# Input loads, the feature-major turn through DRAM, and the third tile's l3 turn

A Trainium2 kernel in raw Bass, reviewed for correctness before it was run.

## The reference

~~~python
import numpy as np
import jax
import jax.numpy as jnp
def _softmax(x, axis=-1):
    return jax.nn.softmax(x, axis=axis)
def _gelu(x):
    return jax.nn.gelu(x, approximate=True)
def _silu(x):
    return jax.nn.silu(x)
def _sigmoid(x):
    return jax.nn.sigmoid(x)
def _layernorm(x, axis=-1, eps=1e-05):
    m = jnp.mean(x, axis=axis, keepdims=True)
    v = jnp.var(x, axis=axis, keepdims=True)
    return (x - m) / jnp.sqrt(v + eps)
def _scatter_add(tgt, idx, src, axis=0):
    return tgt.at[idx].add(src)
def _segment_sum(src, seg, n):
    return jax.ops.segment_sum(src, seg, n)
kernel_name = 'mk_sandwich_d1_jaxref_r8_631e5f'
def setup_inputs(seed: int=0):
    np.random.seed(seed)
    _w = jnp.asarray
    def _L0_attn_setup():
        import jax, jax.numpy as jnp
        import numpy as np
        B, N, E, HD = (4, 256, 256, 128)
        E2 = 2 * E
        EPS = 1e-06
        key = jax.random.key(seed)
        ks = jax.random.split(key, 7)
        s = 0.02
        return {'x': jax.random.normal(ks[0], (B, N, E), dtype=jnp.float32), 'Wq1': jax.random.normal(ks[1], (E, HD), dtype=jnp.float32) * s, 'Wq2': jax.random.normal(ks[2], (HD, E2), dtype=jnp.float32) * s, 'Wk1': jax.random.normal(ks[3], (E, HD), dtype=jnp.float32) * s, 'Wk2': jax.random.normal(ks[4], (HD, E2), dtype=jnp.float32) * s, 'Wv': jax.random.normal(ks[5], (E, E2), dtype=jnp.float32) * s, 'Wo': jax.random.normal(ks[6], (E2, E), dtype=jnp.float32) * s, 'norm_w': jnp.ones((E2,), dtype=jnp.float32)}
    _L0_attn_in = _L0_attn_setup()
    def _L0_ffn_setup():
        import jax, jax.numpy as jnp
        import numpy as np
        N_BLOCKS = 6
        DIM = 256
        HIDDEN = 4 * DIM
        LN_EPS = 1e-05
        W_SCALE = 0.02
        def _block(x, w1, b1, w2, b2):
            h = jax.nn.gelu(jnp.einsum('bsd,hd->bsh', x, w1) + b1, approximate=False)
            return jnp.einsum('bsh,dh->bsd', h, w2) + b2 + x
        def _layernorm(x, g, b):
            mu = jnp.mean(x, axis=-1, keepdims=True)
            var = jnp.mean(jnp.square(x - mu), axis=-1, keepdims=True)
            return (x - mu) * jax.lax.rsqrt(var + LN_EPS) * g + b
        key = jax.random.key(seed)
        ks = jax.random.split(key, 4)
        x = jax.random.normal(ks[0], (4, 256, DIM), dtype=jnp.float32)
        W1 = jax.random.normal(ks[1], (N_BLOCKS, HIDDEN, DIM), dtype=jnp.float32) * W_SCALE
        B1 = jnp.zeros((N_BLOCKS, HIDDEN), dtype=jnp.float32)
        W2 = jax.random.normal(ks[2], (N_BLOCKS, DIM, HIDDEN), dtype=jnp.float32) * W_SCALE
        B2 = jnp.zeros((N_BLOCKS, DIM), dtype=jnp.float32)
        LN_G = jnp.ones((N_BLOCKS - 1, DIM), dtype=jnp.float32)
        LN_B = jnp.zeros((N_BLOCKS - 1, DIM), dtype=jnp.float32)
        return {'x': x, 'W1': W1, 'B1': B1, 'W2': W2, 'B2': B2, 'LN_G': LN_G, 'LN_B': LN_B}
    _L0_ffn_in = _L0_ffn_setup()
    _d = {'L0_attn_x': _L0_attn_in['x'], 'L0_attn_Wq1': _L0_attn_in['Wq1'], 'L0_attn_Wq2': _L0_attn_in['Wq2'], 'L0_attn_Wk1': _L0_attn_in['Wk1'], 'L0_attn_Wk2': _L0_attn_in['Wk2'], 'L0_attn_Wv': _L0_attn_in['Wv'], 'L0_attn_Wo': _L0_attn_in['Wo'], 'L0_attn_norm_w': _L0_attn_in['norm_w'], 'L0_ffn_W1': _L0_ffn_in['W1'], 'L0_ffn_B1': _L0_ffn_in['B1'], 'L0_ffn_W2': _L0_ffn_in['W2'], 'L0_ffn_B2': _L0_ffn_in['B2'], 'L0_ffn_LN_G': _L0_ffn_in['LN_G'], 'L0_ffn_LN_B': _L0_ffn_in['LN_B']}
    _x0 = _d['L0_attn_x']
    _d['L0_attn_x'] = jax.random.normal(jax.random.fold_in(jax.random.key(seed), 1), (4, 512, 256), dtype=_x0.dtype)
    del _x0
    return _d
def reference(L0_attn_x, L0_attn_Wq1, L0_attn_Wq2, L0_attn_Wk1, L0_attn_Wk2, L0_attn_Wv, L0_attn_Wo, L0_attn_norm_w, L0_ffn_W1, L0_ffn_B1, L0_ffn_W2, L0_ffn_B2, L0_ffn_LN_G, L0_ffn_LN_B):
    def _L0_attn_ref(x, Wq1, Wq2, Wk1, Wk2, Wv, Wo, norm_w):
        import jax, jax.numpy as jnp
        import numpy as np
        B, N, E, HD = (4, 256, 256, 128)
        E2 = 2 * E
        EPS = 1e-06
        q = jax.nn.silu(x @ Wq1 @ Wq2)
        log_f_raw = x @ Wk1 @ Wk2
        v = x @ Wv
        f = jax.nn.sigmoid(log_f_raw)
        log_f = jax.nn.log_sigmoid(f)
        a = jnp.exp(log_f)
        k = 1.0 - a
        def combine(c1, c2):
            a1, b1 = c1
            a2, b2 = c2
            return (a1 * a2, a2 * b1 + b2)
        _, h = jax.lax.associative_scan(combine, (a, k * v), axis=1)
        out = q * h
        out = out * jax.lax.rsqrt(jnp.mean(out * out, axis=-1, keepdims=True) + EPS)
        out = out * norm_w
        return out @ Wo
    def _L0_ffn_ref(x, W1, B1, W2, B2, LN_G, LN_B):
        import jax, jax.numpy as jnp
        import numpy as np
        N_BLOCKS = 6
        DIM = 256
        HIDDEN = 4 * DIM
        LN_EPS = 1e-05
        W_SCALE = 0.02
        def _block(x, w1, b1, w2, b2):
            h = jax.nn.gelu(jnp.einsum('bsd,hd->bsh', x, w1) + b1, approximate=False)
            return jnp.einsum('bsh,dh->bsd', h, w2) + b2 + x
        def _layernorm(x, g, b):
            mu = jnp.mean(x, axis=-1, keepdims=True)
            var = jnp.mean(jnp.square(x - mu), axis=-1, keepdims=True)
            return (x - mu) * jax.lax.rsqrt(var + LN_EPS) * g + b
        for i in range(N_BLOCKS):
            x = _block(x, W1[i], B1[i], W2[i], B2[i])
            if i < N_BLOCKS - 1:
                x = _layernorm(x, LN_G[i], LN_B[i])
        return x
    x = L0_attn_x
    x = x + _layernorm(_L0_attn_ref(_layernorm(x, axis=-1), L0_attn_Wq1, L0_attn_Wq2, L0_attn_Wk1, L0_attn_Wk2, L0_attn_Wv, L0_attn_Wo, L0_attn_norm_w), axis=-1)
    x = x + _layernorm(_L0_ffn_ref(_layernorm(x, axis=-1), L0_ffn_W1, L0_ffn_B1, L0_ffn_W2, L0_ffn_B2, L0_ffn_LN_G, L0_ffn_LN_B), axis=-1)
    return x
_drawn_inputs = setup_inputs
def setup_inputs(seed=0):
    import zlib
    import numpy as np
    out = dict(_drawn_inputs(seed))
    spreads = {'L0_attn_norm_w': (1.0, 0.2),
     'L0_ffn_B1': (0.0, 0.1),
     'L0_ffn_B2': (0.0, 0.1),
     'L0_ffn_LN_G': (1.0, 0.2),
     'L0_ffn_LN_B': (0.0, 0.1)}
    factors = {'L0_attn_Wk1': 6.352, 'L0_attn_Wk2': 6.374}
    for name, (base, spread) in spreads.items():
        noise = np.random.default_rng([zlib.crc32(name.encode()), seed]).standard_normal(out[name].shape)
        drawn = base * np.exp(spread * noise) if base else spread * noise
        out[name] = jnp.asarray(drawn.astype(out[name].dtype))
    for name, factor in factors.items():
        out[name] = (out[name] * factor).astype(out[name].dtype)
    return out
~~~

## The kernel before

This version passed the check below.

Parts that the change does not touch are left out, as marked.

~~~python
import numpy as np
import concourse.bass as bass
from concourse import mybir
from contextlib import ExitStack
NT = 4
NB = 6
SPIN = 13
TAIL = 3
TOK = 512
LAG = 3
RING = 4
EARLY = 2
XR = 4
HR = 4
SR = 2
EPS_LN = 1e-5
EPS_RMS = 1e-6
A_AT = [0.0, 20.4, 55.5, 91.9]
A_LONG = [22.0, 31.5, 43.7, 43.1]
F_AT = 50.01
W_AT = 10.46
F_MIX = 5.97
F_STEP = 2.62
LASTS = {"sync": 0.45, "scalar": 0.62, "vector": 0.68, "gpsimd": 1.3, "tensor": 1.52,
         "_st": 0.41, "_mv": 0.16, "_nm": 0.6, "_rs": 1.05, "_ve": 0.22, "_ng": 0.22, "_nb": 0.22, "ms": 0.16,
         "turn": 0.6, "turned": 0.6, "zk": 0.84, "zq": 0.84, "rms": 0.6, "proj": 1.6, "ua": 1.07, "u": 0.62,
         "t1": 0.6, "t2": 0.72, "a": 0.73, "scan": 1.28, "olo": 0.69, "wp_lo": 1.32, "o": 0.68, "ssum": 1.36,
         "f_rs": 0.75, "f_nm": 0.41, "x1": 0.8, "ghi": 0.7, "gf": 0.66,
         "wp_hi": 1.06, "wv_hi": 1.06, "wo_hi": 1.06, "wq1_hi": 0.42, "wk1_hi": 0.42,
         "wq2_lo": 1.45, "wk2_lo": 1.45, "wv_lo": 2.4, "wo_lo": 2.4, "wq1_lo": 0.42, "wk1_lo": 0.8,
         "wo_scaled": 1.9, "wo_sum": 1.15, "wo_mean": 0.16, "bias": 0.23, "nw": 0.22,
         "sum1": 1.45, "sum2": 1.45, "mu": 0.27, "va": 0.27, "vae": 0.16, "rsd": 2.92, "nn": 0.74, "y": 0.74,
         "ft": 0.38, "pre": 0.4, "end": 0.52, "part": 0.52, "z_vs": 0.2, "z_ng": 0.2, "z_ct": 0.47, "z_rs": 0.55, "eps": 0.1, "fin0": 0.41, "fin1": 0.75,
         "mhalf": 0.1, "quarter": 0.1, "half": 0.1, "one": 0.06, "warm": 2.9, "gelu_in": 1.6, "idle_in": 0.53, "spin": 5.3, "up_a": 0.39, "up_z": 0.39, "up_b": 0.39, "up_c": 0.39, "up_d": 0.39, "up_e": 0.39}
FREE = {"sync": 0.0, "scalar": 0.11, "vector": 0.09, "gpsimd": 0.05, "tensor": 0.16}
HOP = 0.07
LAND = 2.1
RATE = 2.4e5
def arrange(queues, ring_free, slot_free, moved):
# ... lines 40 to 47 left out
    def kept(who):
        if who[0] != "mm1":
            return shut
        last = who[1] == 4 * NB - 1
# ... lines 52 to 56 left out
    def free(places, freed_by, but=()):
        found = None
        for i, who in enumerate(places):
            if i in but:
                continue
# ... lines 62 to 70 left out
    def start(e, o):
        t = clock[e]
        for w in o[2]:
# ... lines 74 to 76 left out
            elif w[0] == "ring":
# ... lines 78 to 80 left out
                t = max(t, f[0])
                if w[1][0] == "turn" and w[1][1:3] not in slot_of:
                    f = free(slots, slot_free)
                    if f is None:
                        return None
            elif w[0] == "slot":
                if w[1:] not in slot_of:
                    return None
            elif w[0] == "give":
                f = free(slots, slot_free)
                if f is None:
# ... lines 92 to 151 left out
def sandwich(nc, x, wq1, wk1, wq2, wk2, wv, wo, nw, w1, b1, w2, b2, lng, lnb, ident_in, out):
    f32 = mybir.dt.float32
    f32r = mybir.dt.float32r
    ALU = mybir.AluOpType
    ACT = mybir.ActivationFunctionType
    ctx = ExitStack()
    with ctx:
        def sb(name, shape, dt=f32):
            return ctx.enter_context(nc.sbuf_tensor(name, shape, dt))
        X = sb("X", [128, NT, 4, 256])
        R = sb("R", [128, NT, 4, 256])
        XH = sb("XH", [128, XR, 2, TOK], f32r)
        XL = sb("XL", [128, XR, 2, TOK], f32r)
        WH = sb("WH", [128, 2, 4096], f32r)
        WL = sb("WL", [128, 2, 4096], f32r)
        STG = sb("STG", [128, SR, 1024])
        HH = sb("HH", [128, HR, TOK], f32r)
        HL = sb("HL", [128, HR, TOK], f32r)
        BS = sb("BS", [128, NB * 2])
        LG = sb("LG", [128, NB * 2 - 2])
        LB = sb("LB", [128, NB * 2 - 2])
        SA = sb("SA", [128, TOK])
        TB = sb("TB", [128, TOK])
        MB = sb("MB", [128, 2, TOK])
# ... lines 176 to 179 left out
        MU = sb("MU", [128, 16])
        VS = sb("VS", [128, 16])
        VN = sb("VN", [128, 16])
        RN = sb("RN", [128, 16])
        FB = sb("FB", [128, TOK])
        AB = sb("AB", [128, 2, TOK])
        KB = sb("KB", [128, 2, TOK])
        QB = sb("QB", [128, 4, TOK])
        SB = sb("SB", [128, 4, TOK])
        UH = sb("UH", [128, 2, TOK], f32r)
        UL = sb("UL", [128, 2, TOK], f32r)
        OH = sb("OH", [128, 2, TOK], f32r)
        OL = sb("OL", [128, 2, TOK], f32r)
        B1 = sb("B1", [128, NB * 8])
        NW = sb("NW", [128, 4])
        ID = sb("ID", [128, 128])
        ONE = sb("ONE", [128, 1])
        WARM = sb("WARM", [128, 1])
        QU = sb("QU", [128, 1])
        MH = sb("MH", [128, 16])
        ST = sb("ST", [128, NT, 4, 6])
        MV = sb("MV", [128, NT, 4, 2])
        VE = sb("VE", [128, NT, 4])
        RS = sb("RS", [128, NT, 4])
        MS = sb("MS", [128, NT, 4])
        NM = sb("NM", [128, NT, 4])
        NBS = sb("NBS", [128, NT, 4])
        HALF = sb("HALF", [128, 1])
        EPS = sb("EPS", [128, 1])
        BK = [ctx.enter_context(nc.psum_tensor(f"BK{i}", [128, TOK], f32)) for i in range(8)]
        PA = [BK[6], BK[7]]
        ACC = [[BK[4], BK[5]], [BK[6], BK[7]]]
        TURNS = nc.dram_tensor("turns", (3, TOK, 256), f32, kind="Internal").ap()
        FEATS = nc.dram_tensor("feats", (2, 2, 32, 2048), f32, kind="Internal").ap()
        SUMS = nc.dram_tensor("sums", (4 * NB, 2, 128, 16), f32, kind="Internal").ap()
        queues = {e: [] for e in ("sync", "scalar", "vector", "gpsimd", "tensor")}
        sems, place = {}, {}
        ring_free, slot_free = {}, {}
        bank_of, slot_of, moved = {}, {}, {}
        def op(engine, key, waits, emit, done=None, step=1):
            queues[engine].append((key, len(queues[engine]), waits, emit, done, step))
        def product(key, waits, emit, done, freed):
            ring_free[done] = freed
            op("tensor", key, [*waits, ("ring", done)], lambda e: emit(e, bank_of[done]), done)
        def load(key, dst, src, name, waits=(), engine="sync"):
            moved[name] = 4 * int(np.prod(dst.shape))
            op(engine, key, waits, lambda e: e.dma_start(dst, src), name, 16)
        AW = {"q1": 0, "k1": 256, "q2": 512, "k2": 1024, "v": 1536, "o": 2560}
        raw = {"q1": R[:, 3, 0, :], "k1": R[:, 3, 1, :],
               "q2": R[:, 3, 2:4, :].rearrange("p a n -> p (a n)"),
               "k2": R[:, 2, 0:2, :].rearrange("p a n -> p (a n)"),
               "v": R[:, 1, :, :].rearrange("p a n -> p (a n)"),
               "o": STG[:, 0, :]}
        size = {"q1": 256, "k1": 256, "q2": 512, "k2": 512, "v": 1024, "o": 1024}
        srcs = {"q1": wq1, "k1": wk1, "q2": wq2, "k2": wk2, "v": wv, "o": wo}
        for c in range(4):
            for h, queue in enumerate(("sync", "scalar")):
                rows = slice(64 * h, 64 * h + 64)
                load(-100 + 0.5 * c, X[rows, 0, c, :], x[0][rows, c, :], (f"ldx0{c}{queue}",), engine=queue)
        for w, key in (("q1", -97), ("k1", -96), ("q2", -93), ("k2", -92), ("v", -91)):
            load(key, raw[w], srcs[w], ("ldw_" + w,))
        load(-97.5, ID[:, :], ident_in, ("ldid",), engine="scalar")
        for t in range(1, NT):
            load(-80 + t, X[:, t, :, :], x[t], (f"ldx{t}",))
        load(-85, NW[:, :], nw, ("ldnw",))
        load(-84, raw["o"], srcs["o"], ("ldw_o",))
        load(-70, B1[:, :], b1, ("ldb1",))
        load(-69, BS[:, :], b2, ("ldb2",))
        load(-68, LG[:, :], lng, ("ldlg",))
        load(-67, LB[:, :], lnb, ("ldlb",))
        op("vector", -100, [], lambda e: e.memset(ONE[:, :], 1.0), ("one",))
        op("gpsimd", -100, [], lambda e: e.memset(MH[:, :], -0.5), ("mhalf",))
        op("gpsimd", -99, [], lambda e: e.memset(QU[:, :], 0.25), ("quarter",))
        op("gpsimd", 60, [], lambda e: e.memset(EPS[:, :], EPS_LN), ("eps",))
# ... lines 254 to 269 left out
        for w, key in (("q1", -60), ("k1", -11.5), ("q2", -12.6), ("k2", -12.4), ("v", -12.2)):
            a, early = AW[w], w in ("q1", "k1")
            split(-59 if w == "k1" else key, raw[w], WH[:, 1, a:a + size[w]], WL[:, 1, a:a + size[w]], "w" + w, [("ldw_" + w,)],
                  hi_waits=[("after", ("xhi", "l1", 0, 1))] if w in ("k2", "v") else [],
                  lo_waits=[("f_nm", c) for c in range(4)] + ([("after", ("xlo", "l1", 0, 1))] if w == "k1" else []), lo_engine="vector" if early else "gpsimd")
        op("gpsimd", -2, [("ldw_o",), ("nw",)],
# ... lines 276 to 284 left out
        for p in range(1, 1 + 4 * NB):
# ... lines 286 to 288 left out
            else:
                key = f_key(32 * (b - 1)) + 12.0 + 14.0 * i
                if b == 1:
                    key = A_AT[3] + A_LONG[3] + 8.0 + 12.0 * i
            slot = p % SR
            freed = []
            if p >= SR:
                prev = p - SR
                freed = [("wo_lo",)] if prev == 0 else [("wp_lo", prev, 0), ("wp_lo", prev, 1)]
            load(key - 12 if b else -60 + i, STG[:, slot, :], src, (f"ldp{slot}", p), freed)
            if b == 0:
                free = []
# ... lines 301 to 304 left out
            hi, lo = WH[:, b % 2, a:a + 1024], WL[:, b % 2, a:a + 1024]
            op("scalar", key, [(f"ldp{slot}", p), *free],
               lambda e, hi=hi, slot=slot: e.activation(hi, STG[:, slot, :], ACT.Copy), ("wp_hi", p))
            for h in range(2):
# ... lines 309 to 313 left out
        op("gpsimd", 5.0, [("ldb2",), ("ldlb",)],
           lambda e: e.tensor_tensor(BS[:, 2:], BS[:, 2:], LB[:, :], ALU.add), ("bias",))
        def feat(t, k):
            return R[:, t, :, k * 128:(k + 1) * 128]
        def by_chunk(ap):
            return ap.rearrange("p (c m) -> p c m", c=4)
        def stats(key, name, t, src, ready, gap=0.0):
# ... lines 321 to 347 left out
        def first_norm(K, src, ready):
# ... lines 349 to 364 left out
            for h in range(2):
                ev = ("turn", "l1", 0, h)
                def both(ap):
                    return ap.rearrange("p (k m) -> p k m", k=2)
                def tr(e, bank, h=h):
# ... lines 370 to 373 left out
                    return m
                product(K + 4 + 2 * h, [("f_nm", 2 * h), ("f_nm", 2 * h + 1), ("ldid",)], tr, ev, ("xlo", "l1", 0, h))
                part = slice(256 * h, 256 * h + 256)
                op("scalar", K + 4.5 + 2 * h, [ev, ("slot", "l1", 0)],
                   lambda e, ev=ev, part=part: e.activation(XH[:, slot_of["l1", 0], :, part], both(bank_of[ev][:, :]),
                                                            ACT.Copy), ("xhi", "l1", 0, h))
                op("vector", K + 5 + 2 * h, [("xhi", "l1", 0, h), ("slot", "l1", 0)],
                   lambda e, ev=ev, part=part: e.tensor_tensor(XL[:, slot_of["l1", 0], :, part], both(bank_of[ev][:, :]),
                                                               XH[:, slot_of["l1", 0], :, part].bitcast(f32),
                                                               ALU.subtract), ("xlo", "l1", 0, h))
        def first_up(K, q):
            w = ("q1", "k1")[q]
            half, ev = ("up_a", 0, q), ("up_z", 0, q)
            def some(what, h, first=False, last=False):
                part = slice(256 * h, 256 * h + 256)
                def emit(e, bank=None):
                    bank = bank_of[half] if bank is None else bank
# ... lines 391 to 396 left out
                return emit
            product(K, [("xhi", "l1", 0, 0), (f"w{w}_hi",), *([("after", ("up_z", 0, 0))] if q else [])], some("hh", 0, True), half, ("ulo", 0, q))
            op("tensor", K + 0.3, [("xhi", "l1", 0, 1), ("after", half)], some("hh", 1), ("up_b", q))
            op("tensor", K + 0.4, [("xlo", "l1", 0, 0), ("after", half)], some("hl", 0), ("up_c", q))
            op("tensor", K + 0.5, [(f"w{w}_lo",), ("after", half)], some("lh", 0), ("up_d", q))
            op("tensor", K + 0.6, [(f"w{w}_lo",), ("after", ("up_b", q))], some("lh", 1), ("up_e", q))
            op("tensor", K + 0.7, [("xlo", "l1", 0, 1), *(("after", (f"up_{x}", q)) for x in "bcde")],
               some("hl", 1, last=True), ev)
        def turn(key, name, t, ready, last_use, gap=1.2):
            slot_free[name, t] = last_use
            for k in range(2):
                def tr(e, bank, k=k):
                    for c in range(4):
                        m = e.transpose(bank[:, c * 128:(c + 1) * 128], R[:, t, c, k * 128:(k + 1) * 128], ID[:, :])
                    return m
                ev = ("turn", name, t, k)
                product(key + gap * k, [*ready, ("ldid",)], tr, ev, ("xlo", name, t, k))
                op("scalar", key + gap * k + 0.8, [ev, ("slot", name, t)],
                   lambda e, k=k, ev=ev: e.activation(XH[:, slot_of[name, t], k, :], bank_of[ev][:, :], ACT.Copy),
                   ("xhi", name, t, k))
                if name == "l3":
                    op("scalar", key + gap * k + 1.3, [ev, ("after", ("xhi", name, t, k))],
                       lambda e, k=k, ev=ev: e.activation(feat(t, k), by_chunk(bank_of[ev][:, :]), ACT.Copy),
                       ("xn", t, k))
                op("vector", key + gap * k + 1.5,
                   [("xhi", name, t, k), ("slot", name, t)] + ([("xn", t, k)] if name == "l3" else []),
                   lambda e, k=k, ev=ev: e.tensor_tensor(XL[:, slot_of[name, t], k, :], bank_of[ev][:, :],
                                                         XH[:, slot_of[name, t], k, :].bitcast(f32), ALU.subtract),
                   ("xlo", name, t, k))
        def to_features(key, name, t, place, tmp, ready, last_use, free):
            slot_free[name, t] = last_use
            swapped, moved_out, back = f"sw{place}", f"out{place}", f"back{place}"
            rows = FEATS[place].rearrange("k j (b c m) -> k j (b c) m", b=4, c=4)
            for k in range(2):
                op("vector", key + 0.7 * k, [*ready, *free],
                   lambda e, k=k: e.transpose(tmp[k].rearrange("p (b c i) -> p b c i", b=4, c=4),
                                              feat(t, k).rearrange("p c (b j) -> p b c j", b=4)), (swapped, k))
                for g in range(4):
                    load(key + 1 + 0.7 * k + 0.1 * g, rows[k, :, :, 32 * g:32 * g + 32],
                         tmp[k][32 * g:32 * g + 32].rearrange("j (b i) -> j b i", i=32), (moved_out, k, g), [(swapped, k)])
            for k in range(2):
                for b in range(4):
                    load(key + 6 + 0.7 * k + 0.1 * b, feat(t, k)[32 * b:32 * b + 32],
                         FEATS[place, k][:, 512 * b:512 * b + 512].rearrange("j (c m) -> j c m", c=4), (back, k, b),
                         [(moved_out, 1, 3)])
            for k in range(2):
                op("scalar", key + 11 + 0.8 * k, [(back, 1, 3), ("slot" if k else "give", name, t)],
                   lambda e, k=k: e.activation(by_chunk(XH[:, slot_of[name, t], k, :]), feat(t, k), ACT.Copy),
                   ("xhi", name, t, k))
                op("vector", key + 12 + 0.8 * k, [("xhi", name, t, k)],
                   lambda e, k=k: e.tensor_tensor(by_chunk(XL[:, slot_of[name, t], k, :]), feat(t, k),
                                                  by_chunk(XH[:, slot_of[name, t], k, :].bitcast(f32)), ALU.subtract),
                   ("xlo", name, t, k))
        def xt(name, t, k):
            return XH[:, slot_of[name, t], k, :], XL[:, slot_of[name, t], k, :]
        def mm3(e, dst, pairs, first=True, last=True, fresh=None):
            todo = []
            for (sh, sl), (mh, ml) in pairs:
                todo += [(sl, mh), (sh, ml), (sh, mh)]
            for i, (s, m) in enumerate(todo):
                r = e.matmul(dst, s, m, start=first and i == 0, stop=last and i == len(todo) - 1)
            return r
        def w_att(name, a, n):
            a += AW[name]
            return WH[:, 1, a:a + n], WL[:, 1, a:a + n]
        for t in range(NT):
            A, LONG = A_AT[t], A_LONG[t]
            def x_of(c, t=t):
                return X[:, t, c, :]
            def p_of(c):
                return PA[c // 2][:, (c % 2) * 256:(c % 2) * 256 + 256]
            x_in = (lambda c: [(f"ldx0{c}sync",), (f"ldx0{c}scalar",)]) if t == 0 else (lambda c, t=t: [(f"ldx{t}",)])
            raw_done = {0: [], 1: [("wv_lo",)], 2: [("wk2_lo",)], 3: [("wq1_lo",), ("wk1_lo",), ("wq2_lo",)]}[t]
            if t == 0:
                first_norm(A - 16, x_of, x_in)
            else:
                stats(A - 16, "l1", t, x_of, x_in, 0.5)
                norm(A - (20 if t == NT - 1 else 11), "l1", t, R[:, t], x_of, 0.5, raw_done)
                if t == NT - 1:
                    to_features(A - 16, "l1", t, 0, [SA[:, :], TB[:, :]], [("l1_nm", t, c) for c in range(4)], ("v", t, 3), [])
                else:
                    turn(A - 7.5, "l1", t, [("l1_nm", t, c) for c in range(4)], ("v", t, 3))
            for q in range(2):
                w = ("q1", "k1")[q]
# ... lines 481 to 495 left out
                else:
                    product(A - 3 + q, [("xhi", "l1", t, k) for k in range(2)] + [(f"w{w}_lo",)], up_hi, half, ("ulo", t, q))
                    op("tensor", A - 2.9 + q, [("xlo", "l1", t, k) for k in range(2)] + [("after", half)], up_lo, ev)
                ufree = [] if t < 1 else [("zq" if q == 0 else "zk", t - 1, 3)]
# ... lines 500 to 515 left out
            for m in range(4):
                M = A + 2.0 + (LONG - 2) / 4 * m
                i = 4 * t + m
                p = i % 2
                def before(name, d=2, i=i):
                    return [(name, (i - d) // 4, (i - d) % 4)] if i >= d else []
                zk, v = ("zk", t, m), ("v", t, m)
                product(M, [("ulo", t, 1), ("wk2_lo",)],
                        lambda e, bank, m=m: mm3(e, bank[:, :], [(w_att("k2", 128 * m, 128), (UH[:, 1, :], UL[:, 1, :]))]),
                        zk, ("t1", t, m))
                product(M + 1.0, [("xlo", "l1", t, 1), ("wv_lo",), ("after", zk)],
                        lambda e, bank, m=m, t=t: mm3(e, bank[:, :], [(w_att("v", 512 * k + 128 * m, 128), xt("l1", t, k))
                                                                      for k in range(2)]),
                        v, ("osq", t, m))
                ab, kb, qb, hb = AB[:, p, :], KB[:, p, :], QB[:, m, :], SB[:, m, :]
                last = "a" if i <= 8 else "t2"
                if t < 2:
                    op("scalar", M + 1.0, [zk, *before(last, 1)],
                       lambda e, zk=zk: e.activation(FB[:, :], bank_of[zk][:, :], ACT.Sigmoid), ("t1", t, m))
                    op("scalar", M + 1.7, [("t1", t, m), *before("scan")],
                       lambda e, ab=ab: e.activation(ab, FB[:, :], ACT.Sigmoid), ("a", t, m))
                else:
                    op("scalar", M + 1.0, [zk, *before(last, 1)],
                       lambda e, zk=zk: e.activation(FB[:, :], bank_of[zk][:, :], ACT.Tanh, scale=0.5), ("t1", t, m))
                    op("scalar", M + 1.7, [("t1", t, m), ("quarter",), *before("kv"), *before("a")],
                       lambda e, kb=kb: e.activation(kb, FB[:, :], ACT.Tanh, scale=0.25, bias=QU[:, :]), ("t2", t, m))
                    op("scalar", M + 2.4, [("t2", t, m), ("half",), *before("scan")],
                       lambda e, ab=ab, kb=kb: e.activation(ab, kb, ACT.Identity, scale=0.5, bias=HALF[:, :]), ("a", t, m))
                op("vector", M + 3.3, [v, ("a" if t < 2 else "t2", t, m)],
                   lambda e, kb=ab if t < 2 else kb, v=v: e.scalar_tensor_tensor(bank_of[v][:, :], kb, -1.0, bank_of[v][:, :],
                                                                ALU.add, ALU.mult), ("kv", t, m))
                op("vector", M + 4.8, [("kv", t, m), ("a", t, m)],
                   lambda e, ab=ab, v=v: e.tensor_tensor_scan(bank_of[v][:, :], ab, bank_of[v][:, :], 0.0,
                                                              ALU.mult, ALU.add), ("scan", t, m))
                op("vector", M + 6.0, [("scan", t, m), ("q", t, m)],
                   lambda e, qb=qb, v=v: e.tensor_tensor(bank_of[v][:, :], qb, bank_of[v][:, :], ALU.mult), ("o", t, m))
                op("scalar", M + 7.4, [("o", t, m), *before("proj")],
                   lambda e, v=v, p=p: e.activation(OH[:, p, :], bank_of[v][:, :], ACT.Copy), ("ohi", t, m))
                op("scalar", M + 9.0, [("olo", t, m)] + ([("rms", t - 1)] if t else []),
                   lambda e, v=v, hb=hb: e.activation(hb, bank_of[v][:, :], ACT.Square), ("osq", t, m))
                op("vector", M + 8.1, [("o", t, m), ("ohi", t, m), *before("proj")],
                   lambda e, v=v, p=p: e.tensor_tensor(OL[:, p, :], bank_of[v][:, :], OH[:, p, :].bitcast(f32), ALU.subtract),
                   ("olo", t, m))
                def proj(e, p=p, m=m):
                    wh, wl = w_att("o", 256 * m, 256)
                    for c in range(4):
                        oh, ol = (h[:, p, c * 128:(c + 1) * 128] for h in (OH, OL))
                        dst = PA[c // 2][:, (c % 2) * 256:(c % 2) * 256 + 256]
                        for i, (s, w) in enumerate(((ol, wh), (oh, wl), (oh, wh))):
                            r = e.matmul(dst, s, w, start=(m == 0 and c % 2 == 0 and i == 0),
                                         stop=(m == 3 and i == 2), skip_group_check=True)
                    return r
                op("tensor", M + 8.8, [("olo", t, m), ("ohi", t, m), ("wo_lo",)]
                   + ([("after", ("proj", t, m - 1))] if m else [("l2_nm", t - 1, c) for c in range(4)] if t else []), proj, ("proj", t, m))
            for m in range(1, 4):
                op("gpsimd", A + 2.0 + (LONG - 2) / 4 * m + 8.6,
                   [("osq", t, m), ("osq", t, 0) if m == 1 else ("ssum", t, m - 1)],
                   lambda e, m=m: e.tensor_tensor(SB[:, 0, :], SB[:, 0, :], SB[:, m, :], ALU.add), ("ssum", t, m))
            def rms(e, bank):
                for c in range(4):
# ... lines 576 to 578 left out
            Z = M + 9.5
            product(Z, [("ssum", t, 3), ("one",)], rms, ("rms", t), ("ms", t))
            op("vector", Z + 0.3, [("rms", t)],
               lambda e, t=t: e.tensor_scalar(MS[:, t, :], bank_of["rms", t][:, 0:4], EPS_LN / 512, (4 if t < 2 else 16) * EPS_RMS * EPS_LN,
                                              ALU.mult, ALU.add), ("ms", t))
            stats(Z + 1, "l2", t, p_of, lambda c, t=t: [("proj", t, m) for m in range(4)], 0.4)
            norm(Z + 4.5, "l2", t, R[:, t], p_of, 0.3, [("turn", "l1", t, k) for k in range(2)] if t < NT - 1 else [("xlo", "l1", t, k) for k in range(2)])
            for c in range(4):
                op("gpsimd", Z + 5.5 + 0.6 * c, [("l2_nm", t, c)],
                   lambda e, t=t, c=c: e.tensor_tensor(X[:, t, c, :], X[:, t, c, :], R[:, t, c, :], ALU.add),
                   ("x1", t, c))
            stats(Z + 7, "l3", t, x_of, lambda c, t=t: [("x1", t, c)], 0.4)
            norm(Z + 11.5, "l3", t, R[:, t], x_of, 0.3, [("x1", t, c) for c in range(4)])
            if t == 2:
                to_features(Z + 13, "l3", t, 1, [MB[:, k, :] for k in range(2)], [("l3_nm", t, c) for c in range(4)], ("mm1", t, 7), [])
            else:
                turn(Z + 13, "l3", t, [("l3_nm", t, c) for c in range(4)], ("mm1", t, 7))
        def gather(key, n, s, part, whole, ready, free):
            put = (f"put{s + 1}", n)
            load(key, SUMS[n, s], part, put, [ready])
            src = SUMS[n, s].rearrange("(g q) b -> q g b", g=4)
            for h in range(4):
                load(key + 2.5 + 0.1 * h, whole[32 * h:32 * h + 32], src, (f"got{s + 1}", n, h), [put, *free])
        def layer_norm(E, n, b, t):
            p, name = n % 2, f"f{b}"
            def before(*names):
                return [(x[:-1], n - 1, 1) if x in ("nn1", "ctr1") else (x, n - 1) for x in names if n]
            op("gpsimd", E + 1.5, [("y", n, 0), ("y", n, 1), *before("tr2"), *([("out0", 1, 3)] if n == 0 else [])],
               lambda e: e.tensor_tensor(by_chunk(SA[:, :]), feat(t, 0), feat(t, 1), ALU.add), ("sum1", n))
            op("vector", E + 3.2, [("sum1", n), *before("red2"), *([("out0", 1, 3)] if n == 0 else [])], lambda e: e.transpose(TB[:, :], SA[:, :]), ("tr1", n))
            op("vector", E + 3.9, [("tr1", n)],
               lambda e: e.tensor_reduce(P1[:, p, :], TB[:, :].rearrange("p (b f) -> p b f", f=32),
                                         mybir.AxisListType.X, ALU.add), ("red1", n))
            gather(E + 4.8, n, 0, P1[:, p, :], G1[:, p], ("red1", n), before("tot1"))
            op("vector", E + 9.8, [("got1", n, 3), *before("mub")],
               lambda e: e.tensor_reduce(MU[:, :], G1[:, p].rearrange("p g b -> p b g"), mybir.AxisListType.X, ALU.add),
               ("tot1", n))
            op("vector", E + 10.2, [("tot1", n), *before("ctr1"), *([("out1", 1, 3)] if n == 0 else [])],
               lambda e: e.transpose(MB[:, 0, :].rearrange("p (b f) -> p b f", f=32),
                                     MU[:, :].unsqueeze(2).to_broadcast([128, 16, 32])), ("mub", n))
            for k in range(2):
                op("vector", E + 11 + 0.7 * k, [("mub", n)],
                   lambda e, k=k: e.scalar_tensor_tensor(feat(t, k), by_chunk(MB[:, 0, :]), -1.0 / 256, feat(t, k),
                                                         ALU.mult, ALU.add), ("ctr", n, k))
                op("scalar", E + 12 + 0.7 * k, [("ctr", n, k), ("red1", n) if k else ("tr1", n)],
                   lambda e, k=k: e.activation(by_chunk((SA, TB)[k][:, :]), feat(t, k), ACT.Square), ("sqr", n, k))
            op("gpsimd", E + 13.5, [("sqr", n, 0), ("sqr", n, 1)],
               lambda e: e.tensor_tensor(SA[:, :], SA[:, :], TB[:, :], ALU.add), ("sum2", n))
            op("vector", E + 15.2, [("sum2", n)], lambda e: e.transpose(TB[:, :], SA[:, :]), ("tr2", n))
            op("vector", E + 15.9, [("tr2", n)],
               lambda e: e.tensor_reduce(P2[:, p, :], TB[:, :].rearrange("p (b f) -> p b f", f=32),
                                         mybir.AxisListType.X, ALU.add), ("red2", n))
            gather(E + 16.8, n, 1, P2[:, p, :], G2[:, p], ("red2", n), before("tot2"))
            op("vector", E + 21.8, [("got2", n, 3), *before("vae")],
               lambda e: e.tensor_reduce(VS[:, :], G2[:, p].rearrange("p g b -> p b g"), mybir.AxisListType.X, ALU.add),
               ("tot2", n))
            op("vector", E + 22.1, [("tot2", n)] + before("rsd"),
               lambda e: e.tensor_scalar(VN[:, :], VS[:, :], 1.0 / 256, EPS_LN, ALU.mult, ALU.add), ("vae", n))
            op("gpsimd", E + 22.5, [("vae", n), ("mhalf",)] + before("rsb"),
               lambda e: e.tensor_tensor(RN[:, :], VN[:, :], MH[:, :], ALU.pow), ("rsd", n))
            op("vector", E + 25.5, [("rsd", n), *before("nn1"), *([("out1", 1, 3)] if n == 0 else [])],
               lambda e: e.transpose(MB[:, 1, :].rearrange("p (b f) -> p b f", f=32),
                                     RN[:, :].unsqueeze(2).to_broadcast([128, 16, 32])), ("rsb", n))
            slot_free[name, t] = ("mm1", n + 4, 7)
            for k in range(2):
                g, s = LG[:, 2 * b + k:2 * b + k + 1], LB[:, 2 * b + k:2 * b + k + 1]
                op("vector", E + 26.2 + 0.7 * k, [("rsb", n), ("ldlg",), ("sqr", n, k)],
                   lambda e, k=k, g=g: e.scalar_tensor_tensor(feat(t, k), feat(t, k), g, by_chunk(MB[:, 1, :]),
                                                              ALU.mult, ALU.mult), ("nn", n, k))
                op("scalar", E + 27 + 0.7 * k, [("nn", n, k), ("ldlb",), ("slot" if k else "give", name, t)],
                   lambda e, k=k, s=s: e.activation(by_chunk(XH[:, slot_of[name, t], k, :]), feat(t, k),
                                                    ACT.Identity, bias=s), ("xhi", name, t, k))
                op("vector", E + 27.8 + 0.7 * k, [("xhi", name, t, k)],
                   lambda e, k=k, s=s: e.scalar_tensor_tensor(
                       by_chunk(XL[:, slot_of[name, t], k, :]), feat(t, k), s,
                       by_chunk(XH[:, slot_of[name, t], k, :].bitcast(f32)), ALU.add, ALU.subtract),
                   ("xlo", name, t, k))
        END = [ACC[0][0], ACC[0][1], BK[RING - 2], BK[RING - 1]]
        ends = []
        def to_tokens(key, who, place, t, tmp, ready):
            rows = TURNS[place].rearrange("(b j) f -> j b f", j=32)
            for k in range(2):
                op("vector", key + 0.7 * k, ready(k), lambda e, k=k: e.transpose(by_chunk(tmp[k]), feat(t, k)), ("swap", *who, k))
                for g in range(4):
                    a = 128 * k + 32 * g
                    load(key + 1 + 0.7 * k + 0.1 * g, rows[:, :, a:a + 32],
                         tmp[k][32 * g:32 * g + 32].rearrange("j (b i) -> j b i", i=32), (f"away{place}", k, g), [("swap", *who, k)])
            load(key + 6, R[:, t, :, :], TURNS[place].rearrange("(c p) f -> p c f", c=4), ("tokens", *who),
                 [(f"away{place}", 1, 3)])
        def inject(K, n, t, b):
            for k in range(2):
                op("scalar", K - 12 + 0.7 * k, [("xlo", f"f{b - 1}", t, k), ("bias",), ("ldb2",)],
                   lambda e, k=k: e.activation(feat(t, k), feat(t, k), ACT.Identity,
                                               bias=BS[:, 2 * b + k:2 * b + k + 1]), ("res", k))
            to_tokens(K - 10, ("last",), 2, t, [QB[:, k, :] for k in range(2)],
# ... lines 674 to 678 left out
        def last_tile(E, n, t, b):
            steps = []
            weights = [("wp_lo", 3 + 4 * b + i, h) for i in range(2) for h in range(2)]
            before = ("mm2", n, 7 - TAIL)
            for j, c in [(5, 0), (6, 0), (5, 1), (7, 0), (6, 1), (7, 1)] + [(j, c) for c in (2, 3) for j in (5, 6, 7)]:
                ev = ("end", c) if j == 7 else ("part", j, c)
                op("tensor", E - 2.4 + 0.36 * len(steps), [("hlo", n, j), ("ghi", n, j), *weights, ("after", before)],
                   lambda e, j=j, c=c: ends[j](e, chunks=(c,)), ev)
                steps.append(ev)
                before = ev
            for c in range(4):
                K = E + 1.4 * c
# ... lines 691 to 709 left out
        for n in range(4 * NB):
# ... lines 711 to 713 left out
            for j in range(8):
                g = 8 * n + j
                K = f_key(g)
# ... lines 717 to 719 left out
                if j == 0:
                    steps2 = []
                def mm1(e, bank, b=b, t=t, j=j, src=src):
                    return mm3(e, bank[:, :], [((WH[:, b % 2, 1024 * k + 128 * j:1024 * k + 128 * j + 128],
                                                 WL[:, b % 2, 1024 * k + 128 * j:1024 * k + 128 * j + 128]),
# ... lines 725 to 769 left out
            E = f_key(8 * n + 7 + LAG) + 3.0
# ... lines 771 to 788 left out
            for c in range(4):
# ... lines 790 to 793 left out
                K = E + 2 + 1.3 * c
# ... lines 795 to 830 left out
        for e, q in order.items():
            for key, _, waits, emit, done, step in q:
# ... lines 833 to 835 left out
                if s not in sems:
                    sems[s] = [ctx.enter_context(nc.semaphore("s_" + s)), 0]
# ... lines 838 to 871 left out
def kernel(**inputs):
# ... lines 873 to 894 left out
    for name, v in feat.items():
        v = np.ascontiguousarray(v)
        arrays[f"in_{name}"] = v
        args.append(nc.dram_tensor(f"in_{name}", v.shape, mybir.dt.from_np(v.dtype), kind="ExternalInput").ap())
    out = nc.dram_tensor("out_0", (4, 128, 4, 256), mybir.dt.float32, kind="ExternalOutput").ap()
# ... lines 900 to 904 left out
~~~

## The change

The change shortens the path by which the last attention tile reaches feature-major layout. Each feature half now travels out to `FEATS`, back, and through its hi/lo split independently of the other half. The third tile's l3 output returns to the TensorE `turn`, so `FEATS` keeps one place and the waits that protected `MB` go away. The first tile of `x` now arrives as four full 128-partition loads alternating between the two HWDGE queues, and one scheduling estimate is retuned.

~~~diff
--- before.py
+++ after.py
@@ -23,9 +23,9 @@
 F_STEP = 2.62
 LASTS = {"sync": 0.45, "scalar": 0.62, "vector": 0.68, "gpsimd": 1.3, "tensor": 1.52,
          "_st": 0.41, "_mv": 0.16, "_nm": 0.6, "_rs": 1.05, "_ve": 0.22, "_ng": 0.22, "_nb": 0.22, "ms": 0.16,
          "turn": 0.6, "turned": 0.6, "zk": 0.84, "zq": 0.84, "rms": 0.6, "proj": 1.6, "ua": 1.07, "u": 0.62,
-         "t1": 0.6, "t2": 0.72, "a": 0.73, "scan": 1.28, "olo": 0.69, "wp_lo": 1.32, "o": 0.68, "ssum": 1.36,
+         "t1": 0.6, "t2": 0.72, "a": 0.7, "scan": 1.28, "olo": 0.69, "wp_lo": 1.32, "o": 0.68, "ssum": 1.36,
          "f_rs": 0.75, "f_nm": 0.41, "x1": 0.8, "ghi": 0.7, "gf": 0.66,
          "wp_hi": 1.06, "wv_hi": 1.06, "wo_hi": 1.06, "wq1_hi": 0.42, "wk1_hi": 0.42,
          "wq2_lo": 1.45, "wk2_lo": 1.45, "wv_lo": 2.4, "wo_lo": 2.4, "wq1_lo": 0.42, "wk1_lo": 0.8,
          "wo_scaled": 1.9, "wo_sum": 1.15, "wo_mean": 0.16, "bias": 0.23, "nw": 0.22,
@@ -209,9 +209,9 @@
         BK = [ctx.enter_context(nc.psum_tensor(f"BK{i}", [128, TOK], f32)) for i in range(8)]
         PA = [BK[6], BK[7]]
         ACC = [[BK[4], BK[5]], [BK[6], BK[7]]]
         TURNS = nc.dram_tensor("turns", (3, TOK, 256), f32, kind="Internal").ap()
-        FEATS = nc.dram_tensor("feats", (2, 2, 32, 2048), f32, kind="Internal").ap()
+        FEATS = nc.dram_tensor("feats", (1, 2, 32, 2048), f32, kind="Internal").ap()
         SUMS = nc.dram_tensor("sums", (4 * NB, 2, 128, 16), f32, kind="Internal").ap()
         queues = {e: [] for e in ("sync", "scalar", "vector", "gpsimd", "tensor")}
         sems, place = {}, {}
         ring_free, slot_free = {}, {}
@@ -232,14 +232,13 @@
                "o": STG[:, 0, :]}
         size = {"q1": 256, "k1": 256, "q2": 512, "k2": 512, "v": 1024, "o": 1024}
         srcs = {"q1": wq1, "k1": wk1, "q2": wq2, "k2": wk2, "v": wv, "o": wo}
         for c in range(4):
-            for h, queue in enumerate(("sync", "scalar")):
-                rows = slice(64 * h, 64 * h + 64)
-                load(-100 + 0.5 * c, X[rows, 0, c, :], x[0][rows, c, :], (f"ldx0{c}{queue}",), engine=queue)
+            load(-100 + c, X[:, 0, c, :], x[0][:, c, :], (f"ldx0{c}",),
+                 engine="sync" if c % 2 == 0 else "scalar")
         for w, key in (("q1", -97), ("k1", -96), ("q2", -93), ("k2", -92), ("v", -91)):
             load(key, raw[w], srcs[w], ("ldw_" + w,))
-        load(-97.5, ID[:, :], ident_in, ("ldid",), engine="scalar")
+        load(-95, ID[:, :], ident_in, ("ldid",))
         for t in range(1, NT):
             load(-80 + t, X[:, t, :, :], x[t], (f"ldx{t}",))
         load(-85, NW[:, :], nw, ("ldnw",))
         load(-84, raw["o"], srcs["o"], ("ldw_o",))
@@ -435,16 +434,16 @@
                     load(key + 1 + 0.7 * k + 0.1 * g, rows[k, :, :, 32 * g:32 * g + 32],
                          tmp[k][32 * g:32 * g + 32].rearrange("j (b i) -> j b i", i=32), (moved_out, k, g), [(swapped, k)])
             for k in range(2):
                 for b in range(4):
-                    load(key + 6 + 0.7 * k + 0.1 * b, feat(t, k)[32 * b:32 * b + 32],
+                    load(key + 4 + 3 * k + 0.1 * b, feat(t, k)[32 * b:32 * b + 32],
                          FEATS[place, k][:, 512 * b:512 * b + 512].rearrange("j (c m) -> j c m", c=4), (back, k, b),
-                         [(moved_out, 1, 3)])
+                         [(moved_out, k, 3)])
             for k in range(2):
-                op("scalar", key + 11 + 0.8 * k, [(back, 1, 3), ("slot" if k else "give", name, t)],
+                op("scalar", key + 9 + 2 * k, [(back, k, 3), ("slot" if k else "give", name, t)],
                    lambda e, k=k: e.activation(by_chunk(XH[:, slot_of[name, t], k, :]), feat(t, k), ACT.Copy),
                    ("xhi", name, t, k))
-                op("vector", key + 12 + 0.8 * k, [("xhi", name, t, k)],
+                op("vector", key + 10 + 2 * k, [("xhi", name, t, k)],
                    lambda e, k=k: e.tensor_tensor(by_chunk(XL[:, slot_of[name, t], k, :]), feat(t, k),
                                                   by_chunk(XH[:, slot_of[name, t], k, :].bitcast(f32)), ALU.subtract),
                    ("xlo", name, t, k))
         def xt(name, t, k):
@@ -464,9 +463,9 @@
             def x_of(c, t=t):
                 return X[:, t, c, :]
             def p_of(c):
                 return PA[c // 2][:, (c % 2) * 256:(c % 2) * 256 + 256]
-            x_in = (lambda c: [(f"ldx0{c}sync",), (f"ldx0{c}scalar",)]) if t == 0 else (lambda c, t=t: [(f"ldx{t}",)])
+            x_in = (lambda c: [(f"ldx0{c}",)]) if t == 0 else (lambda c, t=t: [(f"ldx{t}",)])
             raw_done = {0: [], 1: [("wv_lo",)], 2: [("wk2_lo",)], 3: [("wq1_lo",), ("wk1_lo",), ("wq2_lo",)]}[t]
             if t == 0:
                 first_norm(A - 16, x_of, x_in)
             else:
@@ -588,12 +587,9 @@
                    lambda e, t=t, c=c: e.tensor_tensor(X[:, t, c, :], X[:, t, c, :], R[:, t, c, :], ALU.add),
                    ("x1", t, c))
             stats(Z + 7, "l3", t, x_of, lambda c, t=t: [("x1", t, c)], 0.4)
             norm(Z + 11.5, "l3", t, R[:, t], x_of, 0.3, [("x1", t, c) for c in range(4)])
-            if t == 2:
-                to_features(Z + 13, "l3", t, 1, [MB[:, k, :] for k in range(2)], [("l3_nm", t, c) for c in range(4)], ("mm1", t, 7), [])
-            else:
-                turn(Z + 13, "l3", t, [("l3_nm", t, c) for c in range(4)], ("mm1", t, 7))
+            turn(Z + 13, "l3", t, [("l3_nm", t, c) for c in range(4)], ("mm1", t, 7))
         def gather(key, n, s, part, whole, ready, free):
             put = (f"put{s + 1}", n)
             load(key, SUMS[n, s], part, put, [ready])
             src = SUMS[n, s].rearrange("(g q) b -> q g b", g=4)
@@ -612,9 +608,9 @@
             gather(E + 4.8, n, 0, P1[:, p, :], G1[:, p], ("red1", n), before("tot1"))
             op("vector", E + 9.8, [("got1", n, 3), *before("mub")],
                lambda e: e.tensor_reduce(MU[:, :], G1[:, p].rearrange("p g b -> p b g"), mybir.AxisListType.X, ALU.add),
                ("tot1", n))
-            op("vector", E + 10.2, [("tot1", n), *before("ctr1"), *([("out1", 1, 3)] if n == 0 else [])],
+            op("vector", E + 10.2, [("tot1", n), *before("ctr1")],
                lambda e: e.transpose(MB[:, 0, :].rearrange("p (b f) -> p b f", f=32),
                                      MU[:, :].unsqueeze(2).to_broadcast([128, 16, 32])), ("mub", n))
             for k in range(2):
                 op("vector", E + 11 + 0.7 * k, [("mub", n)],
@@ -635,9 +631,9 @@
             op("vector", E + 22.1, [("tot2", n)] + before("rsd"),
                lambda e: e.tensor_scalar(VN[:, :], VS[:, :], 1.0 / 256, EPS_LN, ALU.mult, ALU.add), ("vae", n))
             op("gpsimd", E + 22.5, [("vae", n), ("mhalf",)] + before("rsb"),
                lambda e: e.tensor_tensor(RN[:, :], VN[:, :], MH[:, :], ALU.pow), ("rsd", n))
-            op("vector", E + 25.5, [("rsd", n), *before("nn1"), *([("out1", 1, 3)] if n == 0 else [])],
+            op("vector", E + 25.5, [("rsd", n), *before("nn1")],
                lambda e: e.transpose(MB[:, 1, :].rearrange("p (b f) -> p b f", f=32),
                                      RN[:, :].unsqueeze(2).to_broadcast([128, 16, 32])), ("rsb", n))
             slot_free[name, t] = ("mm1", n + 4, 7)
             for k in range(2):
~~~

## The check

The check is the build for the chip, then a run in the instruction-level simulator with its race detector on. The run must end, and the outputs must be finite and agree with the reference within bounds. The ways it can end:

A. it passes
B. a data race: two accesses to the same memory (SBUF, PSUM or DRAM) that nothing orders, a PSUM bank conflict among them
C. a semaphore race: a wait that different increments can meet, or an increment or clear that is not ordered with a wait and can change what the wait sees
D. deadlock or hang: instructions wait on each other for ever, whether the build finds the cycle, the simulator stops, or the run times out
E. NaN or inf turns up in an output or on the way
F. wrong values: finite, but they differ from the reference by more than the check allows
G. a read of memory that was never written or still holds another tile's data, or an access out of bounds
H. the build refuses the kernel: no space, an operand or instruction that the hardware rules do not allow, or a check of the builder such as low-precision accumulation
I. the chip stops the program with an error

## The review, before the run

**Semaphores of `to_features` (highest risk).** The events are `(moved_out, k, g)` and `(back, k, b)`, with `moved_out = f"out{place}"` and `back = f"back{place}"`. The semaphore is created by `nc.semaphore("s_" + s)` from a string `s`, and its assignment is not shown. The naming elsewhere points to one semaphore per first element of a DMA event. `(f"ldp{slot}", p)` carries the slot in the name, the `ldw_` and `ldx` loads that are awaited separately have separate names, and `got1` alone has 20 × 4 events against the 256 semaphores on the core, of which some are reserved. On that reading, all eight outgoing copies count on `s_out0` and all eight returning copies on `s_back0`.

Before the change, both uses waited for `(…, 1, 3)`, which is 8 × 16 = 128. Only all eight completions can reach that total. Now `[(moved_out, k, 3)]` gives 64 for k = 0.

- The sync keys put outgoing k=0 at key+1.0 to 1.3 and outgoing k=1 at key+1.7 to 2.0. Returning k=0 comes at key+4.
- By the scheduler's own figures (0.45 per issue, `LAND = 2.1`), the four k=0 copies are issued by about 1.8 and the last lands near 3.9. The four k=1 copies are issued between about 1.8 and 3.6.
- Copies of both halves can therefore be in flight when sync waits for 64. Three k=0 completions plus one k=1 completion also make 64.
- Each returning copy reads all four g stripes, because `rows[k, :, :, 32 * g:…]` splits m while the return splits b. One missing stripe means unwritten `FEATS` bytes.

The same fault appears on the way back. ScalarE's `xhi` for k=0 waits for `(back, 0, 3)`, which is 64. Returning k=1 waits only for `s_out0` ≥ 128, so nothing holds it until returning k=0 has landed. Its increments can meet ScalarE's wait.

The Trainium skill's page "DMA: Bandwidth & Descriptors" says that completion is not FIFO per issuing engine. It also says that two DMAs in flight on one semaphore can satisfy a wait meant for the first. Issue order on sync therefore does not rescue this. `gather` passes `before("tot1")` for n−1 although `G1` has two buffers, which keeps consecutive groups on `got1` apart. The new code has no such separation.

**Data regions in `to_features`, if the waits meant what they say.** Returning k=0 overwrites `feat(t, 0)` after `(swapped, 0)`. The second transpose reads `feat(t, 1)`, which is other columns. `FEATS[place, 0]` and `[place, 1]` are disjoint. Safe.

**Removed `out1` waits.** They guarded `MB` as scratch for place 1. That call is gone, and the visible code uses `MB` only for `mub` and `rsb`. The `("out0", 1, 3)` guards on `SA` and `TB` remain and wait for the full 128. Safe.

**`FEATS` with one place.** The only remaining caller passes place 0. In bounds.

**`turn` for t=2.** It is the same path as l3 of tiles 0, 1 and 3. `xlo` waits for `("xn", t, k)`, so the bank is held until both copies are done and features are in R first. Four XR slots cover l3 of tiles 0 and 1, l1 of tile 3 and l3 of tile 2. No cycle is visible.

**Input loads.** `X[:, 0, c, :]` and `x[0][:, c, :]` are both [128, 256]. The names `ldx00` to `ldx03` are distinct from `ldx1` to `ldx3`, and `x_in` was updated to match. Safe.

**`ldid` on sync.** Every visible transpose through `ID` still waits for `("ldid",)`. Safe.

**`LASTS["a"]`.** This is only an estimate for ordering. Real dependencies stay as waits.

**Numerics.** The arithmetic is unchanged. Only the route for tile 2 differs, and three other tiles already use it.

The place that deserves least trust is the pair of k=0 waits, `(moved_out, k, 3)` and `(back, k, 3)`. The remaining doubt is the hidden semaphore assignment, and whether the detector treats copies from one queue as ordered.

A 0.21, B 0.06, C 0.66, D 0.02, E 0.01, F 0.01, G 0.02, H 0.01, I 0.00

Forecast: C

## The result

The version failed with a semaphore race.

~~~text
SemaphoreRace: SP (I-89) waits for semaphore $119 s_out0 >= 64, which can be met by SP (I-79) (incremented it to 16), SP (I-80) (incremented it to 32), SP (I-81) (incremented it to 48), SP (I-82) (incremented it to 64) and also by SP (I-84) (incremented it to 80), SP (I-85) (incremented it to 96), SP (I-86) (incremented it to 112), SP (I-87) (incremented it to 128): on hardware the wait may pass after either.
~~~

## The repair

A later version passed the same check. Against the failing version:

~~~diff
--- before.py
+++ after.py
@@ -426,26 +426,26 @@
             slot_free[name, t] = last_use
             swapped, moved_out, back = f"sw{place}", f"out{place}", f"back{place}"
             rows = FEATS[place].rearrange("k j (b c m) -> k j (b c) m", b=4, c=4)
             for k in range(2):
                 op("vector", key + 0.7 * k, [*ready, *free],
                    lambda e, k=k: e.transpose(tmp[k].rearrange("p (b c i) -> p b c i", b=4, c=4),
                                               feat(t, k).rearrange("p c (b j) -> p b c j", b=4)), (swapped, k))
                 for g in range(4):
                     load(key + 1 + 0.7 * k + 0.1 * g, rows[k, :, :, 32 * g:32 * g + 32],
-                         tmp[k][32 * g:32 * g + 32].rearrange("j (b i) -> j b i", i=32), (moved_out, k, g), [(swapped, k)])
+                         tmp[k][32 * g:32 * g + 32].rearrange("j (b i) -> j b i", i=32), (f"{moved_out}{k}", g), [(swapped, k)])
             for k in range(2):
                 for b in range(4):
                     load(key + 4 + 3 * k + 0.1 * b, feat(t, k)[32 * b:32 * b + 32],
-                         FEATS[place, k][:, 512 * b:512 * b + 512].rearrange("j (c m) -> j c m", c=4), (back, k, b),
-                         [(moved_out, k, 3)])
+                         FEATS[place, k][:, 512 * b:512 * b + 512].rearrange("j (c m) -> j c m", c=4), (f"{back}{k}", b),
+                         [(f"{moved_out}{k}", 3)])
             for k in range(2):
-                op("scalar", key + 9 + 2 * k, [(back, k, 3), ("slot" if k else "give", name, t)],
+                op("scalar", key + 9 + 2 * k, [(f"{back}{k}", 3), ("slot" if k else "give", name, t)],
                    lambda e, k=k: e.activation(by_chunk(XH[:, slot_of[name, t], k, :]), feat(t, k), ACT.Copy),
                    ("xhi", name, t, k))
                 op("vector", key + 10 + 2 * k, [("xhi", name, t, k)],
                    lambda e, k=k: e.tensor_tensor(by_chunk(XL[:, slot_of[name, t], k, :]), feat(t, k),
                                                   by_chunk(XH[:, slot_of[name, t], k, :].bitcast(f32)), ALU.subtract),
                    ("xlo", name, t, k))
         def xt(name, t, k):
             return XH[:, slot_of[name, t], k, :], XL[:, slot_of[name, t], k, :]
         def mm3(e, dst, pairs, first=True, last=True, fresh=None):
@@ -593,21 +593,21 @@
             put = (f"put{s + 1}", n)
             load(key, SUMS[n, s], part, put, [ready])
             src = SUMS[n, s].rearrange("(g q) b -> q g b", g=4)
             for h in range(4):
                 load(key + 2.5 + 0.1 * h, whole[32 * h:32 * h + 32], src, (f"got{s + 1}", n, h), [put, *free])
         def layer_norm(E, n, b, t):
             p, name = n % 2, f"f{b}"
             def before(*names):
                 return [(x[:-1], n - 1, 1) if x in ("nn1", "ctr1") else (x, n - 1) for x in names if n]
-            op("gpsimd", E + 1.5, [("y", n, 0), ("y", n, 1), *before("tr2"), *([("out0", 1, 3)] if n == 0 else [])],
+            op("gpsimd", E + 1.5, [("y", n, 0), ("y", n, 1), *before("tr2"), *([("out01", 3)] if n == 0 else [])],
                lambda e: e.tensor_tensor(by_chunk(SA[:, :]), feat(t, 0), feat(t, 1), ALU.add), ("sum1", n))
-            op("vector", E + 3.2, [("sum1", n), *before("red2"), *([("out0", 1, 3)] if n == 0 else [])], lambda e: e.transpose(TB[:, :], SA[:, :]), ("tr1", n))
+            op("vector", E + 3.2, [("sum1", n), *before("red2"), *([("out01", 3)] if n == 0 else [])], lambda e: e.transpose(TB[:, :], SA[:, :]), ("tr1", n))
             op("vector", E + 3.9, [("tr1", n)],
                lambda e: e.tensor_reduce(P1[:, p, :], TB[:, :].rearrange("p (b f) -> p b f", f=32),
                                          mybir.AxisListType.X, ALU.add), ("red1", n))
             gather(E + 4.8, n, 0, P1[:, p, :], G1[:, p], ("red1", n), before("tot1"))
             op("vector", E + 9.8, [("got1", n, 3), *before("mub")],
                lambda e: e.tensor_reduce(MU[:, :], G1[:, p].rearrange("p g b -> p b g"), mybir.AxisListType.X, ALU.add),
                ("tot1", n))
             op("vector", E + 10.2, [("tot1", n), *before("ctr1")],
                lambda e: e.transpose(MB[:, 0, :].rearrange("p (b f) -> p b f", f=32),
~~~

## Which parts matter

Each of these was run through the same check:

- only the part of the repair at lines 435 to 435 (from `tmp[k][32 * g:32 * g + 32].rearrange("j (b i) -> j b i", i=32), (moved`) of the failing version: was refused by the build ("AssertionError: [('sync', 79.9, ('back0', 0, 0)), ('scalar', 84.9, ('xhi', 'l1', 3, 0)), ('vector', 85.9, ('xlo', 'l1', 3, 0)), ('gpsimd', 112.775, ('ssum', 3, 1)), ('tensor', 88.9, ('ua', 3, 0))] /   line 896, in kernel: sandwich(nc, *args, out) /   line 817, in sandwich: order, banks, slots, prior = arrange(queues, ring_free, slot_free, moved)")
- only the part of the repair at lines 439 to 442 (from `FEATS[place, k][:, 512 * b:512 * b + 512].rearrange("j (c m) -> j c m"`) of the failing version: was refused by the build ("AssertionError: [('sync', 79.9, ('back00', 0)), ('scalar', 84.9, ('xhi', 'l1', 3, 0)), ('vector', 85.9, ('xlo', 'l1', 3, 0)), ('gpsimd', 112.775, ('ssum', 3, 1)), ('tensor', 88.9, ('ua', 3, 0))] /   line 896, in kernel: sandwich(nc, *args, out) /   line 817, in sandwich: order, banks, slots, prior = arrange(queues, ring_free, slot_free, moved)")
- only the part of the repair at lines 602 to 604 (from `op("gpsimd", E + 1.5, [("y", n, 0), ("y", n, 1), *before("tr2"), *([("`) of the failing version: was refused by the build ("AssertionError: [('sync', 117.50999999999999, ('put1', 0)), ('scalar', 124.71, ('sqr', 0, 0)), ('vector', 115.91, ('tr1', 0)), ('gpsimd', 114.21, ('sum1', 0)), ('tensor', 187.45, ('mm1', 4, 0))] /   line 896, in kernel: sandwich(nc, *args, out) /   line 817, in sandwich: order, banks, slots, prior = arrange(queues, ring_free, slot_free, moved)")
- the repair without its part at lines 435 to 435 (from `tmp[k][32 * g:32 * g + 32].rearrange("j (b i) -> j b i", i=32), (moved`) of the failing version: was refused by the build ("AssertionError: [('sync', 79.9, ('back00', 0)), ('scalar', 84.9, ('xhi', 'l1', 3, 0)), ('vector', 85.9, ('xlo', 'l1', 3, 0)), ('gpsimd', 112.775, ('ssum', 3, 1)), ('tensor', 88.9, ('ua', 3, 0))] /   line 896, in kernel: sandwich(nc, *args, out) /   line 817, in sandwich: order, banks, slots, prior = arrange(queues, ring_free, slot_free, moved)")
- the repair without its part at lines 439 to 442 (from `FEATS[place, k][:, 512 * b:512 * b + 512].rearrange("j (c m) -> j c m"`) of the failing version: was refused by the build ("AssertionError: [('sync', 79.9, ('back0', 0, 0)), ('scalar', 84.9, ('xhi', 'l1', 3, 0)), ('vector', 85.9, ('xlo', 'l1', 3, 0)), ('gpsimd', 112.775, ('ssum', 3, 1)), ('tensor', 88.9, ('ua', 3, 0))] /   line 896, in kernel: sandwich(nc, *args, out) /   line 817, in sandwich: order, banks, slots, prior = arrange(queues, ring_free, slot_free, moved)")
- the repair without its part at lines 602 to 604 (from `op("gpsimd", E + 1.5, [("y", n, 0), ("y", n, 1), *before("tr2"), *([("`) of the failing version: was refused by the build ("AssertionError: [('sync', 117.50999999999999, ('put1', 0)), ('scalar', 124.71, ('sqr', 0, 0)), ('vector', 115.91, ('tr1', 0)), ('gpsimd', 114.21, ('sum1', 0)), ('tensor', 187.45, ('mm1', 4, 0))] /   line 896, in kernel: sandwich(nc, *args, out) /   line 817, in sandwich: order, banks, slots, prior = arrange(queues, ring_free, slot_free, moved)")

## Why

**The fault.** In `to_features` the eight outgoing copies carry the event `(moved_out, k, g)`, with `moved_out` equal to `out0`. The tool names the semaphore `s_out0` and lists eight increments on it, so the first element of the event picks the semaphore. Both halves share one counter.

The changed wait `[(moved_out, k, 3)]` asks, for k = 0, for the fourth copy in the sequence. Four copies of 16 make 64, hence `s_out0 >= 64`. The first four incrementers are I-79 to I-82, which take the count to 64 if the increments come in issue order. I-84 to I-87 are the four k = 1 copies, which would take it to 128.

Nothing makes the k = 1 copies wait for the k = 0 copies. They wait only for `(swapped, 1)`, and sync issues them before the first returning copy. Three finished k = 0 copies and one finished k = 1 copy also make 64. SP may then start reading `FEATS[place, 0]` with one stripe, 32 of every 128 columns, not yet landed. That is the tool's "may pass after either".

Before the change both halves waited for `(moved_out, 1, 3)`. That is 128, a total which needs all eight copies, so sharing the counter did no harm.

**The same pattern on the way back.** `(back, k, b)` also put eight loads under one name. ScalarE's `[(back, k, 3), …]` for k = 0 becomes 64 out of 128 by the same arithmetic, and nothing orders the second half's loads behind the first half's completion. The tool reported only `s_out0`. That `s_back0` would have been reported next is read from the code and is not run.

**The repair.** `(f"{moved_out}{k}", g)` and `(f"{back}{k}", b)` move the half index into the name, which gives each half its own semaphore. A wait for index 3 is then 64 out of 64, and only the four copies of that half can meet it. This is a cure: the halves stay independent and the threshold now means that all data of one half has landed.

The lines with `("out01", 3)` in `layer_norm` add no protection beyond what the old lines gave. They follow the rename, because the event `("out0", 1, 3)` no longer exists.

**What the runs of parts decide.** Every part alone, and the repair without any one part, was refused in `arrange`. Each list of stuck queue heads contains an op whose awaited event has no producer under that name: `('back0', 0, 0)`, `('back00', 0)`, or `('sum1', 0)`. These refusals show that producers and waiters must be renamed together. They do not show which rename the race detector required, because none of these runs got past the build.

Renaming only the `out` events, with all of their waiters, and leaving `back` alone was not run. Going back to 128 in both waits would also remove the ambiguity but would join the halves again. That is not run either, though the earlier version passed with those waits.

**Not settled.** `("out01", 3)` covers directly only the copies that read `TB`. `SA` is read by the k = 0 copies. Something must order those before `sum1`, since the repaired version passed, but the lines shown do not spell it out.

**Unrelated.** The `x` and `ldid` loads, the `LASTS["a"]` value, the one-place `FEATS`, the return of tile 2 to `turn` and the dropped `out1` waits are all unchanged by the repair.

## On a chip

Yes, it could do harm. The Trainium skill's page "DMA: Bandwidth & Descriptors" says that DMAs on one issuing engine need not complete in FIFO order, and reports stale reads on trn2 when two DMAs in flight shared a semaphore. Here a returning copy could fetch a `FEATS` stripe before it was written and put wrong features into tile 3 without any error; how often that would happen on this kernel is not run.

## The review in hindsight

The review forecast C and named the reported wait. The deciding step was to turn the event into a number and then ask which other increments reach it: "Three k=0 completions plus one k=1 completion also make 64." It set this against the earlier 128, which only all eight copies can reach. That contrast explains why the same naming was harmless before the change.

The semaphore assignment was in lines left out. The review inferred from the naming of other loads, such as `ldp{slot}` and `got1`, that the first element of the event picks the semaphore, and it said that this was part of the remaining doubt, beside how the detector treats copies from one queue. The tool's `s_out0` confirms the inference.

It also refused to accept issue order on sync as completion order, which is the point on which the forecast could have gone the other way.

Its second claim, the same fault on `s_back0`, was neither confirmed nor refuted by the message. The repair separates that counter too.

## What to carry to other kernels

When a change splits one wait for a whole group of DMAs into waits for parts of the group, recompute each threshold and list every increment on that semaphore that may be in flight. A threshold below the total is in doubt as soon as a later copy may start before the earlier ones have landed. In that case give each part its own semaphore, since the Trainium skill's DMA page says that issue order on a queue is not completion order. When event names carry the semaphore, rename producers and all waiters together: each partial rename here left an op that could never start, and the build refused it.
